# A change to a kernel

A Trainium2 kernel in Tile. Each change is traced through the code before it is run; then its result is given, and at the end why.

## The inputs

From the reference program:

~~~python
kernel_name = 'mk_adj_preln_d2_adj_256_fd6e89'
def setup_inputs(seed: int = 0):
    np.random.seed(seed)
    _w = jnp.asarray
    def _rec_inputs():
        import jax
        import jax.numpy as jnp
        _gk = jax.random.key(seed)
        x = -0.0002928 + 1 * jax.random.normal(jax.random.fold_in(_gk, 1), (16, 1024, 256), jnp.float32)
        _a = jax.random.bernoulli(jax.random.fold_in(_gk, 2), 0.0078125, (1024, 1024))
        _a = jnp.logical_or(_a, jnp.swapaxes(_a, -1, -2))
        _a = jnp.logical_or(_a, jnp.eye(1024, dtype=bool))
        _af = _a.astype(jnp.float32)
        _af = _af * jax.random.uniform(jax.random.fold_in(_gk, 3), (1024, 1024), jnp.float32, 0.05, 5.06092)
        adj = _af
        return x, adj
    x, adj = _rec_inputs()
    def _L0_gnn_setup():
        import jax, jax.numpy as jnp
        import numpy as np
        HEADS = 4
        key = jax.random.key(seed)
        k1, k2, k3 = jax.random.split(key, 3)
        B, N, C = (16, 1024, 256)
        x = jax.random.normal(k1, (B, N, C), dtype=jnp.float32)
        para = jnp.ones((1, C, 32, 32), dtype=jnp.float32)
        adj = jax.random.normal(k2, (N, N), dtype=jnp.float32)
        kv_w = jax.random.normal(k3, (C, 2 * C), dtype=jnp.float32) * 0.02
        return {'x': x, 'para': para, 'adj': adj, 'kv_w': kv_w}
    _L0_gnn_all = _L0_gnn_setup()
    _L0_gnn_in = {k: v for k, v in _L0_gnn_all.items() if k in ('para', 'kv_w', )}
    del _L0_gnn_all
    def _L1_gnn_setup():
        import jax, jax.numpy as jnp
        import numpy as np
        EPS = 1e-05
        def _batchnorm(x, gamma, beta):
            mu = jnp.mean(x, axis=0)
            var = jnp.var(x, axis=0)
            return (x - mu) * jax.lax.rsqrt(var + EPS) * gamma + beta
        key = jax.random.key(seed)
        ks = jax.random.split(key, 4)
        b, n, d, h, o = (32, 2048, 256, 512, 256)
        features = jax.random.normal(ks[0], (b, n, d), dtype=jnp.float32)
        A = jax.random.uniform(ks[1], (n, n), dtype=jnp.float32)
        lim1 = float(np.sqrt(6.0 / (d + h)))
        W1 = jax.random.uniform(ks[2], (h, d), minval=-lim1, maxval=lim1, dtype=jnp.float32)
        b1 = jnp.zeros((h,), jnp.float32)
        lim2 = float(np.sqrt(6.0 / (h + o)))
        W2 = jax.random.uniform(ks[3], (o, h), minval=-lim2, maxval=lim2, dtype=jnp.float32)
        b2 = jnp.zeros((o,), jnp.float32)
        g1 = jnp.ones((h,), jnp.float32)
        be1 = jnp.zeros((h,), jnp.float32)
        g2 = jnp.ones((o,), jnp.float32)
        be2 = jnp.zeros((o,), jnp.float32)
        return {'features': features, 'A': A, 'W1': W1, 'b1': b1, 'g1': g1, 'be1': be1, 'W2': W2, 'b2': b2, 'g2': g2, 'be2': be2}
    _L1_gnn_all = _L1_gnn_setup()
    _L1_gnn_in = {k: v for k, v in _L1_gnn_all.items() if k in ('W1', 'b1', 'g1', 'be1', 'W2', 'b2', 'g2', 'be2', )}
    del _L1_gnn_all
    return {
        "x": x,
        "adj": adj,
        "L0_gnn_para": _L0_gnn_in["para"],
        "L0_gnn_kv_w": _L0_gnn_in["kv_w"],
        "L1_gnn_W1": _L1_gnn_in["W1"],
        "L1_gnn_b1": _L1_gnn_in["b1"],
        "L1_gnn_g1": _L1_gnn_in["g1"],
        "L1_gnn_be1": _L1_gnn_in["be1"],
        "L1_gnn_W2": _L1_gnn_in["W2"],
        "L1_gnn_b2": _L1_gnn_in["b2"],
        "L1_gnn_g2": _L1_gnn_in["g2"],
        "L1_gnn_be2": _L1_gnn_in["be2"],
    }
~~~

## The kernel

This version passes the check below. Parts that the changes do not touch are left out, as marked.

~~~python
import math
from contextlib import ExitStack
import concourse.bass as bass
import concourse.tile as tile
from concourse import mybir
from concourse.bass import ts
from concourse.masks import make_identity
from concourse._compat import with_exitstack
F32 = mybir.dt.float32
AF = mybir.ActivationFunctionType
ALU = mybir.AluOpType
AX = mybir.AxisListType
PSUM = bass.MemoryType.PSUM
DRAM = bass.MemoryType.DRAM
P = 128
# ... lines 16 to 35 left out
    g2: bass.AP,
    be2: bass.AP,
    out: bass.AP,
    flag: bass.AP,
):
    nc = tc.nc
    B, N, C = x.shape
    HD = C // HEADS
    F1 = W1.shape[0]
    NC = N // P
    CC = C // P
    FC = F1 // P
    NH = N // 512
    TT = B * N // 512
    SCALE = (1.0 + 1e-06) / (math.sqrt(HD) + 1e-06)
    const = ctx.enter_context(tc.tile_pool(name="fconst", bufs=1))
# ... lines 52 to 57 stand in the diff
    make_identity(nc, ident)
    ones = const.tile([P, 32], F32, tag="ones", name="f_ones")
    nc.vector.memset(ones, 1.0)
    mhalf = const.tile([P, NC], F32, tag="mhalf", name="f_mhalf")
    nc.vector.memset(mhalf, -0.5)
    def column(src, n, name):
        t = const.tile([P, n], F32, tag=name, name=f"f_{name}")
        nc.gpsimd.dma_start(t, src.rearrange("(f p) -> p f", p=P))
        return t
    b1_t, g1_t, be1_t = column(b1, FC, "b1"), column(g1, FC, "g1"), column(be1, FC, "be1")
    b2_t, g2_t, be2_t = column(b2, CC, "b2"), column(g2, CC, "g2"), column(be2, CC, "be2")
    lasting = ctx.enter_context(tc.tile_pool(name="flasting", bufs=1))
    LASTING = ["z"] * 4 + [None] * 2 + ["w2n", "w2T"]
    st1 = const.tile([P, FC, TT, 6], F32, tag="st1", name="f_st1")
    RECS = HEADS * 512 // 32
    most = const.tile([32, RECS], F32, tag="most", name="f_most")
# ... lines 74 to 76 left out
    class BatchNorm:
# ... lines 78 to 83 left out
        def invert(self, f0, f1):
# ... lines 85 to 93 left out
            if self.offset is not None:
# ... lines 95 to 102 left out
    bn1 = BatchNorm(st1, FC, g1_t, be1_t, "bn1")
    zs = {}
    def relu_on(z, f2):
        for i in range(2):
            f = f2 + i
            nc.scalar.activation(
# ... lines 109 to 111 left out
                bias=bn1.t[:, f : f + 1],
                scale=bn1.s[:, f : f + 1],
            )
    def fetch(t, f2, z=None):
        if z is None:
            z = lasting.tile([P, 2, 512], F32, tag="z", name=f"f_z_{t}_{f2}", bufs=4)
        nc.sync.dma_start(z, z1_d[t][:, f2 : f2 + 2, :])
        return z
    def relu(t, f2):
        zs[t, f2] = fetch(t, f2)
        relu_on(zs[t, f2], f2)
    with ExitStack() as stage:
        ps_s = stage.enter_context(tc.tile_pool(name="fps_s", bufs=3, space=PSUM))
        ps_o = stage.enter_context(tc.tile_pool(name="fps_o", bufs=1, space=PSUM))
        ps_t = stage.enter_context(tc.tile_pool(name="fps_t", bufs=1, space=PSUM))
        big = stage.enter_context(tc.tile_pool(name="fbig", bufs=1))
        two = stage.enter_context(tc.tile_pool(name="ftwo", bufs=2))
        w4 = stage.enter_context(tc.tile_pool(name="fw4", bufs=5))
        pp = stage.enter_context(tc.tile_pool(name="fpp", bufs=NC))
        ow = stage.enter_context(tc.tile_pool(name="fow", bufs=1))
        small = stage.enter_context(tc.tile_pool(name="fsmall", bufs=2))
# ... lines 133 to 138 left out
        for c in range(NC):
            if LASTING[c] is None:
# ... lines 141 to 146 left out
            adj_t.append(t)
# ... lines 148 to 150 left out
        class Norm:
            def __init__(self, xt, name, sums=None):
                self.xt, self.sums = xt, sums
# ... lines 154 to 160 left out
            def stats(self, c0, c1):
                for c in range(c0, c1):
                    nc.vector.bn_stats(self.st[:, c, :], self.xt[:, c, :])
                for c in range(c0, c1):
                    nc.vector.bn_aggr(self.mv[:, c, :], self.st[:, c, :])
# ... lines 166 to 168 left out
            def relu(self, c0, c1):
                if c0 == 0:
                    nc.vector.scalar_tensor_tensor(
                        self.shift, self.mv[:, :, 0], -1.0, self.rstd, ALU.mult, ALU.mult
                    )
                    self.h = two.tile([P, NC, C], F32, tag="h", name=f"f_h_{self.name}")
                for c in range(c0, c1):
                    nc.scalar.activation(
# ... lines 177 to 179 left out
                        bias=self.shift[:, c : c + 1],
                        scale=self.rstd[:, c : c + 1],
                        accum_out=None if self.sums is None else self.sums[:, c : c + 1],
                    )
        norms, hs, sums_of, cols, rows, ws = {}, {}, {}, {}, {}, {}
        def prepare_start(b):
            sums_of[b] = small.tile([P, NC], F32, tag="sums", name=f"f_sums_{b}")
            norms[b] = Norm(xs[b], f"a{b}", sums_of[b])
            norms[b].stats(0, NC)
# ... lines 189 to 192 left out
        def prepare_row(b):
# ... lines 194 to 201 left out
            ps = ps_s.tile([P, NC, P], F32, tag="s", name=f"f_rps_{b}")
# ... lines 203 to 206 left out
            nc.scalar.copy(row, ps.rearrange("p c q -> p (c q)"))
        def weights(b, c):
            w = w4.tile([P, N], F32, tag="w4", name=f"f_w_{b}_{c}")
            nc.scalar.activation(
                w, rows[b], AF.Abs, bias=cols[b][:, c : c + 1], scale=0.5 / C
            )
            nc.scalar.activation(w, w, AF.Tanh)
            nc.vector.scalar_tensor_tensor(w, w, 1.0, adj_t[c], ALU.subtract, ALU.mult)
            ws[b, c] = w
        hTs = {}
        def turn_h(b, queue=nc.gpsimd):
            hTs[b] = []
            for d in range(CC):
                t = pp.tile([P, 4, NC, 32], F32, tag="acc", name=f"f_hQ_{b}_{d}", bufs=2)
# ... lines 221 to 224 left out
                to = pp.tile([P, N], F32, tag="p", name=f"f_hT_{b}_{d}")
# ... lines 226 to 231 left out
                hTs[b].append(to)
        def graph(b, between):
            gps = [ps_s.tile([P, N], F32, tag="s", name=f"f_gps_{b}_{d}") for d in range(CC)]
            hT = None
            para_t = []
            for c in range(NC):
                for step in between.get(c, ()):
                    step()
                if c == 5:
                    for d in range(CC):
                        t = w4.tile([P, N], F32, tag="w4", name=f"f_para_{b}_{d}")
                        nc.sync.dma_start(t, para_v[:, d, :])
                        para_t.append(t)
                w = ws.pop((b, c))
                for d in range(CC):
                    for g in range(NH):
# ... lines 248 to 256 left out
            for step in between.get(NC, ()):
# ... lines 258 to 261 left out
            for d in range(CC):
                ps = ps_s.tile([P, N], F32, tag="s", name=f"f_kps_{b}_{d}")
                for g in range(NH):
# ... lines 265 to 272 left out
                nc.scalar.copy(kT[:, d, :], ps)
                nc.vector.tensor_mul(qT[:, d, :], gps[d], para_t[d])
                nc.scalar.activation(qT[:, d, :], qT[:, d, :], AF.Relu, scale=-SCALE)
            for c4 in range(0, NC, 4):
                ps = ps_s.tile([P, 4, C], F32, tag="s", name=f"f_vps_{b}_{c4}")
# ... lines 278 to 286 left out
                nc.scalar.copy(v[:, c4 : c4 + 4, :], ps)
            return qT, kT, v
        def attention(b, qT, kT, v, hooks):
            steps = [(g, pair) for g in range(NH) for pair in range(HEADS // 2)]
            p_of, acc_of, oT_of, o_of, red_of = {}, {}, {}, {}, {}
            def scores(s, within=None):
                g, pair = steps[s]
                for m in range(NC):
                    ps = ps_s.tile([P, 2, 512], F32, tag="s", name=f"f_s_{b}_{s}_{m}")
# ... lines 296 to 304 left out
                    p = pp.tile([P, 2, 512], F32, tag="p", name=f"f_p_{b}_{s}_{m}")
                    nc.scalar.activation(p, ps, AF.Exp)
                    p_of[s, m] = p
                    if m == 1:
                        acc = pp.tile(
                            [P, 2, 512], F32, tag="acc", name=f"f_acc_{b}_{s}", bufs=2
                        )
                        nc.vector.tensor_add(acc, p_of[s, 0], p)
                        acc_of[s] = acc
# ... lines 314 to 317 left out
            def partial(s):
                g, pair = steps[s]
                t = ow.tile([P, 2, 16, 32], F32, tag="sums", name=f"f_sums_{b}_{s}")
# ... lines 321 to 328 left out
                nc.vector.tensor_reduce(red_of[g][:, pair], t, AX.X, ALU.add)
            def values(s):
                g, pair = steps[s]
                o_of[s] = ps_o.tile([P, 512], F32, tag="o", name=f"f_o_{b}_{s}")
# ... lines 333 to 342 left out
                if pair == 0:
                    oT_of[g] = ow.tile(
                        [P, HEADS // 2, 4, 4, 32], F32, tag="oT", name=f"f_oT_{b}_{g}", bufs=2
# ... lines 346 to 350 left out
            def finish(g):
                kept = {}
                def collect():
                    t = ow.tile([32, RECS, 4], F32, tag="parts", name=f"f_parts_{b}_{g}")
                    red = red_of.pop(g).rearrange("p h e j -> p (h e j)")
                    for a in range(4):
                        nc.scalar.copy(t[:, :, a], red[ts(a, 32), :])
                    kept["parts"] = t
                def invert():
                    t = small.tile([32, HEADS // 2, 2, 16], F32, tag="rec", name=f"f_rec_{b}_{g}")
                    every = t.rearrange("p h e j -> p (h e j)")
                    nc.vector.tensor_reduce(every, kept["parts"], AX.X, ALU.add)
# ... lines 363 to 365 left out
                    kept["rec"] = t
                def spread():
                    t = small.tile([P, HEADS // 2, 4, 4], F32, tag="recs", name=f"f_recs_{b}_{g}")
                    for a in range(4):
                        nc.scalar.copy(
                            t[ts(a, 32)].rearrange("p h j c -> p h c j"),
                            kept["rec"][:, :, a // 2].rearrange("p h (c j) -> p h c j", c=4),
                        )
                    kept["recs"] = t
                def scale():
                    oT = oT_of.pop(g)
                    blocks = oT.rearrange("p h j c i -> p (h j c) i")
                    nc.vector.tensor_mul(
                        blocks,
                        blocks,
                        kept["recs"]
# ... lines 382 to 385 left out
                    t = ow.tile(
                        [P, HEADS // 2, 4, 4, 32], F32, tag="att", name=f"f_att_{b}_{g}"
                    )
                    for a in range(4):
                        for j in range(4):
                            nc.sync.dma_start(
                                t[ts(j, 32), :, a].rearrange("r h c i -> r h (c i)"),
                                oT[ts(a, 32), :, j].rearrange("r h c i -> r h (c i)"),
                            )
                    kept["att"] = t
                def add():
                    here = xr[b][:, 4 * g : 4 * g + 4, :].rearrange("p c (h i) -> p c h i", i=32)
                    nc.vector.tensor_add(
                        here, here, kept["att"].rearrange("p h a c i -> p c (h a) i")
                    )
                return [collect, invert, spread, scale, add]
            first = finish(0)
            collect, invert, spread, scale, add = first
# ... lines 404 to 414 left out
            return [add] + finish(1)
        KH = NC // 2
        def block(k, j):
            return ahatT[:, KH * k : KH * (k + 1), ts(j, 512)]
        def third_tiles(b, k):
            return [
                pp.tile([P, 2, 512], F32, tag="p", name=f"f_t{k}_{b}_{i}") for i in range(KH // 2)
# ... lines 422 to 434 left out
                    nc.sync.dma_start(t_d[k][:, 2 * i : 2 * i + 2, :], made[k][i])
            return made
        def load_thirds(b):
            made = [third_tiles(b, k) for k in range(3)]
            for k in range(3):
                for i in range(KH // 2):
                    nc.sync.dma_start(made[k][i], t_d[k][:, 2 * i : 2 * i + 2, :])
            return made
        def linear1(b, h1, thirds, between):
            def a(i, k):
                return h1[:, KH * k : KH * (k + 1), ts(i, P)]
            def pair_of_sums(n):
                return pp.tile([P, 2, KH, P], F32, tag="acc", name=f"f_hs{n}_{b}", bufs=2)
            s12, s34 = pair_of_sums(1), pair_of_sums(3)
            s1, s2, s3, s4 = s12[:, 0], s12[:, 1], s34[:, 0], s34[:, 1]
            nc.vector.tensor_add(s1, a(1, 0), a(1, 1))
# ... lines 451 to 464 stand in the diff
            def resident(k, j):
                return lambda m: block(k, j)[:, m, :]
            def third(k):
                return lambda m: thirds[k][m // 2][:, m % 2, :]
            if b + 2 == B:
                spare = big.tile([P, 4, 512], F32, tag="v", name="f_u")
            else:
                spare = [
                    t[:, i]
                    for t in (
                        ow.tile([P, 2, 512], F32, tag="oT", name=f"f_u{n}_{b}", bufs=2)
                        for n in range(2)
                    )
                    for i in range(2)
                ]
            def kept(n):
                return spare[:, n] if b + 2 == B else spare[n]
# ... lines 482 to 515 stand in the diff
                ps = ps_s.tile([P, 2, 512], F32, tag="s", name=f"f_zps_{t}_{f2}")
                z = w4.tile([P, 2, 512], F32, tag="w4", name=f"f_z1_{t}_{f2}")
                for i in range(2):
                    f = f2 + i
                    for d in range(CC):
                        nc.tensor.matmul(
                            ps[:, i, :],
                            w1T[:, d, ts(f, P)],
                            aggT[:, d, :],
                            start=(d == 0),
                            stop=(d == CC - 1),
# ... lines 527 to 547 stand in the diff
                for g in range(NH):
                    linear1_out(b, g, agg[g], [0])
                bn1.invert(0, 2)
                bn1.affine(0, 2)
                linear1_out(b, 0, agg[0], [2])
                relu_on(zs[0, 0], 0)
# ... lines 554 to 560 stand in the diff
            xr[b] = load_x(b)
        def arrive(b):
            if b < B:
                xs[b] = load_x(b)
        ahatT = big.tile([P, NC, N], F32, tag="ahatT", name="f_ahatT")
        ROW = P // NC
        def columns(i):
            view = ahatT.rearrange("p m (i q) -> p m i q", i=NC)
            return view[:, :, :, ROW * i : ROW * (i + 1)]
        def as_columns(nodes):
            return nodes.rearrange("p (q i) -> p i q", i=NC)
        deg = small.tile([P, NC], F32, tag="deg", name="f_deg", bufs=1)
        rsum = small.tile([P, NC], F32, tag="rsum", name="f_rsum", bufs=1)
        diag = small.tile([P, NC], F32, tag="diag", name="f_diag", bufs=1)
        dinv = small.tile([P, NC], F32, tag="dinv", name="f_dinv", bufs=1)
        drow = []
        def turn_adj(i, copy):
            ps = ps_s.tile([P, NC, P], F32, tag="s", name=f"f_adjps_{i}")
            for m in range(NC):
                nc.tensor.transpose(ps[:, m, :], adj_t[i][:, ts(m, P)], ident)
            copy(columns(i), ps.rearrange("p m (q i) -> p m i q", i=NC))
        def unused(name):
            return pp.tile([P, N], F32, tag="p", name=f"f_unused_{name}")
# ... lines 584 to 591 left out
        def diagonal():
# ... lines 593 to 597 left out
            nc.vector.tensor_reduce(diag, on, AX.X, ALU.add)
# ... lines 599 to 602 left out
        def roots_row():
            t = pp.tile([P, N], F32, tag="p", name="f_drow")
            ps = ps_s.tile([P, NC, P], F32, tag="s", name="f_drowps")
            for c in range(NC):
                nc.tensor.transpose(ps[:, c, :], dinv[:, c : c + 1].to_broadcast([P, P]), ident)
            nc.scalar.copy(
# ... lines 609 to 611 left out
            drow.append(t)
        def scale_adj(m):
            nc.vector.scalar_tensor_tensor(
                ahatT[:, m, :], ahatT[:, m, :], dinv[:, m : m + 1], drow[0], ALU.mult, ALU.mult
            )
        def turned(src, n, k, name):
            ps = ps_s.tile([P, k, n, P], F32, tag="s", name=f"f_{name}ps")
# ... lines 619 to 622 left out
        with tc.manual_schedule(engines={ENG.PE, ENG.Activation, ENG.DVE, ENG.Pool, ENG.SP}):
            prepare_start(0)
            for i in range(2):
                turn_adj(i, nc.scalar.copy)
# ... lines 627 to 629 left out
                turn_adj(i, nc.vector.tensor_copy)
            prepare_row(0)
            weights(0, 0)
            for i in range(4, 6):
                turn_adj(i, nc.vector.tensor_copy)
            weights(0, 1)
            w1n = w4.tile([P, FC, C], F32, tag="w4", name="f_w1n")
            nc.sync.dma_start(w1n, W1.rearrange("(f p) d -> p f d", p=P))
            w1T = big.tile([P, CC, F1], F32, tag="w1T", name="f_w1T")
            def turn_w1():
                nc.scalar.copy(w1T.rearrange("p d f -> p (d f)"), turned(w1n, FC, CC, "w1"))
            qkv = graph(
                0,
                {
                    0: [lambda: weights(0, 2), lambda: turn_h(0, nc.sync)],
                    1: [lambda: weights(0, 3), lambda: turn_adj(6, nc.scalar.copy)],
# ... lines 646 to 652 stand in the diff
            )
            prepare_row(1)
            diagonal()
            for b in range(B):
                hooks = {}
                if b + 1 < B:
                    for c in range(2):
                        hooks.setdefault(c, []).append(lambda c=c: weights(b + 1, c))
                    if b == 0:
                        for m in range(NC):
                            hooks.setdefault(m // 2, []).append(lambda m=m: column_sums(m))
                        hooks[3].append(roots)
                else:
                    w2n = lasting.tile([P, CC, F1], F32, tag="w2n", name="f_w2n")
                    nc.sync.dma_start(w2n, W2.rearrange("(c p) f -> p c f", p=P))
                left = attention(b, *qkv, hooks)
                def more(c):
                    return lambda: weights(b + 1, c)
                norm = Norm(xr[b], f"b{b}")
                between = {
                    0: [
                        lambda: turn_h(b + 1), more(2), left[0], left[1], left[2], more(3),
                        left[3], left[4], more(4),
                    ],
                    1: [more(5)],
                    2: [more(6), lambda: norm.stats(0, 4)],
                    3: [more(7)],
                    4: [left[5], lambda: norm.stats(4, NC), norm.invert],
# ... lines 681 to 684 left out
                if b == 0:
                    scale = [lambda m=m: scale_adj(m) for m in range(NC)]
                    between[3].insert(0, roots_row)
                    between[4] = scale[:3] + between[4] + [scale[3]]
                if b + 1 < B:
                    if 0 < b < B - 2:
                        thirds = load_thirds(b)
                    qkv = graph(b + 1, between)
                    if b == 0:
                        for step in scale[4:]:
                            step()
                        thirds = make_thirds(b)
                if b + 2 < B:
                    linear1_all(
                        b,
                        norm.h,
                        thirds,
# ... lines 702 to 705 left out
                elif b + 1 < B:
                    kept_h = norm.h
                    again(b + 1)
                else:
                    w2T = lasting.tile([P, FC, C], F32, tag="w2T", name="f_w2T")
                    def first():
                        norm.stats(0, 4)
                        left[3]()
                        left[4]()
                    def second():
                        pass
                    def third():
                        left[5]()
                        norm.stats(4, NC)
                        norm.invert()
                        nc.scalar.copy(
                            w2T.rearrange("p f c -> p (f c)"), turned(w2n, CC, FC, "w2")
                        )
                        norm.relu(0, NC)
                        leave(b)
                    for step in left[:3]:
                        step()
                    thirds = load_thirds(b)
                    def nothing():
                        pass
                    linear1_all(b - 1, kept_h, thirds, first, second, third)
                    linear1_all(b, norm.h, thirds, nothing, nothing, nothing)
    with ExitStack() as stage:
        big = stage.enter_context(tc.tile_pool(name="fbig2", bufs=1))
        io = stage.enter_context(tc.tile_pool(name="fio", bufs=NH * (AHEAD - 2)))
        xts = {}
        def load_x1(b, pool=None, tag="x1", bufs=None):
            xts[b] = []
            for h in range(NH):
                t = (pool or io).tile([P, NC // NH, C], F32, tag=tag, name=f"f_x1t_{b}_{h}", bufs=bufs)
                nc.sync.dma_start(t, x1_d[b].rearrange("(p h i) d -> p h i d", h=NH, p=P)[:, h])
                xts[b].append(t)
        st2 = big.tile([P, CC, TT, 6], F32, tag="st2", name="f_st2")
        with tc.manual_schedule(engines={ENG.PE, ENG.Activation, ENG.DVE, ENG.Pool, ENG.SP}):
            bn1.affine(FC - 2, FC)
            z2 = big.tile([P, CC, B - 1, N], F32, tag="z2", name="f_z2")
# ... lines 747 to 750 left out
            def product(ps, t, c, f2):
                for f in range(f2, f2 + 2):
                    nc.tensor.matmul(
                        ps,
                        w2T[:, f, ts(c, P)],
                        zs[t, f2][:, f - f2, :],
                        start=(f == 0),
                        stop=(f == FC - 1),
                    )
            def place(t, c):
                b, g = divmod(t, NH)
                return z2[:, c, b, ts(g, 512)]
            def stats(t, c):
                nc.vector.bn_stats(st2[:, c, t, :], place(t, c))
            sums = lasting.tile([P, 4, 2, P], F32, tag="w2n", name="f_w2s")
            a = lambda i, k: w2T[:, 2 * k : 2 * k + 2, ts(i, P)]
            def weight_sums():
                nc.vector.tensor_add(sums[:, 0], a(1, 0), a(1, 1))
                nc.vector.tensor_sub(sums[:, 1], sums[:, 0], a(0, 0))
                nc.vector.tensor_sub(sums[:, 2], a(0, 0), a(1, 0))
                nc.vector.tensor_sub(sums[:, 3], a(0, 1), sums[:, 1])
            class Pair:
# ... lines 773 to 776 left out
                def load(self):
                    p = self.p
                    t0, t1 = self.t
                    def new(name):
                        return io.tile([P, 2, 512], F32, tag="x1", name=f"f_z{name}_{p}")
                    self.t2, self.t3 = new("t2"), new("t3")
                    self.b[0, 0] = fetch(t0, 0, new("b11"))
                    self.b[1, 0] = fetch(t0, 2)
                    self.b[0, 1] = fetch(t1, 0, new("b12"))
                    self.b[1, 1] = fetch(t1, 2, new("b22"))
                    self.t4 = new("t4")
                def relu(self, k, j):
                    relu_on(self.b[k, j], 2 * k)
                def sums13(self):
                    nc.vector.tensor_sub(self.t3, self.b[1, 1], self.b[0, 1])
                    nc.vector.tensor_sub(self.b[0, 1], self.b[0, 1], self.b[0, 0])
                    self.t1 = self.b[0, 1]
                def sums24(self):
                    nc.vector.tensor_sub(self.t2, self.b[1, 1], self.t1)
                    nc.vector.tensor_sub(self.t4, self.b[1, 0], self.t2)
                def mult(self, ps, left, right, start=False):
                    for m in range(2):
                        nc.tensor.matmul(
                            ps,
                            left[:, m, :],
                            right[:, m, :],
                            start=start and m == 0,
                            stop=(m == 1),
                            skip_group_check=not start,
                        )
                def keep(self, j, c):
                    nc.scalar.copy(place(self.t[j], c), self.x)
                def add(self, j, c, ps):
                    nc.vector.tensor_add(place(self.t[j], c), place(self.t[j], c), ps)
                def m1(self):
                    self.x = bank(f"f_zx_{self.p}")
                    self.mult(self.x, a(0, 0), self.b[0, 0], True)
                def m2(self):
                    ps = bank(f"f_zm2_{self.p}")
                    self.mult(ps, a(0, 1), self.b[1, 0], True)
                    self.add(0, 0, ps)
                def m6(self):
                    self.mult(self.x, sums[:, 1], self.t2)
                def m7(self):
                    self.m = bank(f"f_zm7_{self.p}")
                    self.mult(self.m, sums[:, 2], self.t3, True)
                def m5(self):
                    self.mult(self.x, sums[:, 0], self.t1)
                def m3(self):
                    self.mult(self.x, sums[:, 3], self.b[1, 1])
                def m4(self):
                    self.mult(self.m, a(1, 1), self.t4)
                def out(self, j):
                    self.add(j, 1, self.m)
# ... lines 831 to 843 left out
            def plain(t, ps, f2):
                for c in range(CC):
                    product(ps[c], t, c, f2)
            def plain_out(t, ps):
                for c in range(CC):
                    nc.vector.tensor_copy(place(t, c), ps[c])
                    stats(t, c)
            SEVEN = range(1, B - 3)
            rest = range(2 * SEVEN[-1] + 2, TT - 2)
            def fetch_all(t):
                for f2 in range(0, FC, 2):
                    z = io.tile([P, 2, 512], F32, tag="x1", name=f"f_zz_{t}_{f2}")
                    zs[t, f2] = fetch(t, f2, z)
            def relu_all(t):
                for f2 in range(0, FC, 2):
                    relu_on(zs[t, f2], f2)
# ... lines 860 to 868 left out
            first = pairs[SEVEN[0]]
            first.load()
            for k, j in ((0, 0), (0, 1), (1, 1), (1, 0)):
                first.relu(k, j)
            pairs[SEVEN[1]].load()
            first.sums13()
            first.sums24()
            for t in range(2):
                plain_out(t, begun[t])
            first.m1()
            first.keep(0, 0)
            for p in SEVEN:
# ... lines 881 to 883 left out
                now.m2()
                stats(now.t[0], 0)
# ... lines 886 to 888 left out
                now.m6()
                now.keep(0, 1)
                now.m7()
# ... lines 892 to 894 left out
                now.m5()
                now.keep(1, 1)
                if soon:
                    soon.sums13()
                    soon.m1()
                    soon.keep(0, 0)
                else:
                    for t in rest:
                        fetch_all(t)
                    for t in range(TT - 2, TT):
                        for f2 in range(0, FC, 2):
                            zs[t, f2] = fetch(t, f2)
# ... lines 907 to 912 left out
                now.m3()
# ... lines 914 to 916 left out
                now.m4()
                now.out(0)
                for t, c in ((now.t[1], 1), (now.t[1], 0), (now.t[0], 1)):
                    stats(t, c)
# ... lines 921 to 936 left out
            last = {}
            for t in range(TT - 2, TT):
                relu_all(t)
            for c in range(CC):
                for t in range(TT - 2, TT):
                    ps = ps_last.tile([P, 512], F32, tag="last", name=f"f_z2ps_{t}_{c}")
                    product(ps, t, c, 0)
                    product(ps, t, c, 2)
                    nc.vector.bn_stats(st2[:, c, t, :], ps)
                    last[t % 2, c] = ps
# ... lines 947 to 951 left out
            def finish(b, c, i0, i1):
                s, t = bn2.s[:, c : c + 1], bn2.t[:, c : c + 1]
                def scaled(out, src):
                    if c == 0:
                        nc.scalar.activation(out, src, AF.Identity, bias=t, scale=s)
                    else:
                        nc.vector.tensor_scalar(out, src, s, t, ALU.mult, ALU.add)
                if b + 1 < B:
# ... lines 960 to 962 left out
                else:
# ... lines 964 to 966 left out
                    for g in range(NH):
                        scaled(ready[b, c][:, ts(g, 512)], last[g, c])
            for b in range(B):
# ... lines 970 to 972 left out
                for i0 in range(0, NC, 4):
# ... lines 974 to 981 left out
                    outs.append(ps)
                if b + 1 < B:
# ... lines 984 to 989 left out
                if b + AHEAD < B:
# ... lines 991 to 1032 left out
):
    nc = tc.nc
    B, N, C = x.shape
# ... lines 1036 to 1039 left out
    FC = F1 // P
    NH = N // 512
    TT = B * N // 512
    SCALE = (1.0 + 1e-06) / (math.sqrt(HD) + 1e-06)
    const = ctx.enter_context(tc.tile_pool(name="const", bufs=1))
    dram = ctx.enter_context(tc.tile_pool(name="dram", bufs=1, space=DRAM))
    ps_s = ctx.enter_context(tc.tile_pool(name="ps_s", bufs=2, space=PSUM))
    ps_t = ctx.enter_context(tc.tile_pool(name="ps_t", bufs=2, space=PSUM))
    ps_o = ctx.enter_context(tc.tile_pool(name="ps_o", bufs=2, space=PSUM))
    x1_d = [dram.tile([P, NC, C], F32, tag=f"x1_{b}", name=f"x1_{b}") for b in range(B)]
    z1_d = [dram.tile([P, FC, 512], F32, tag=f"z1_{t}", name=f"z1_{t}") for t in range(TT)]
# ... lines 1051 to 1060 left out
    b1_t, g1_t, be1_t = column(b1, FC, "b1"), column(g1, FC, "g1"), column(be1, FC, "be1")
    b2_t, g2_t, be2_t = column(b2, CC, "b2"), column(g2, CC, "g2"), column(be2, CC, "be2")
    st1 = const.tile([P, FC, TT, 6], F32, tag="st1", name="st1")
# ... lines 1064 to 1078 left out
    with ExitStack() as stage:
        big = stage.enter_context(tc.tile_pool(name="big", bufs=1))
        two = stage.enter_context(tc.tile_pool(name="two", bufs=2))
        w4 = stage.enter_context(tc.tile_pool(name="w4", bufs=3))
        pp = stage.enter_context(tc.tile_pool(name="pp", bufs=8))
        ptp = stage.enter_context(tc.tile_pool(name="ptp", bufs=3))
        small = stage.enter_context(tc.tile_pool(name="small", bufs=3))
# ... lines 1086 to 1097 left out
        w1n = w4.tile([P, FC, C], F32, tag="w4", name="w1n")
        nc.sync.dma_start(w1n, W1.rearrange("(f p) d -> p f d", p=P))
        w1T = big.tile([P, CC, F1], F32, tag="w1T", name="w1T")
        for d in range(CC):
            ps = ps_t.tile([P, FC, P], F32, tag="t", name=f"w1ps_{d}")
            for f in range(FC):
                nc.tensor.transpose(ps[:, f, :], w1n[:, f, ts(d, P)], ident)
            nc.vector.tensor_copy(w1T[:, d, :], ps.rearrange("p f q -> p (f q)"))
        def layernorm_relu(xt, name, sums=None):
            st = small.tile([P, NC, 6], F32, tag="ln_st", name=f"st_{name}")
            mv = small.tile([P, NC, 2], F32, tag="ln_mv", name=f"mv_{name}")
            for c in range(NC):
                nc.vector.bn_stats(st[:, c, :], xt[:, c, :])
# ... lines 1111 to 1117 left out
            nc.vector.scalar_tensor_tensor(shift, mv[:, :, 0], -1.0, rstd, ALU.mult, ALU.mult)
            h = two.tile([P, NC, C], F32, tag="h", name=f"h_{name}")
            for c in range(NC):
                nc.scalar.activation(
# ... lines 1122 to 1124 left out
                    bias=shift[:, c : c + 1],
                    scale=rstd[:, c : c + 1],
                    accum_out=None if sums is None else sums[:, c : c + 1],
                )
            return h
        def prepare(b, xt):
            sums = small.tile([P, NC], F32, tag="sums", name=f"sums_{b}")
            h = layernorm_relu(xt, f"a{b}", sums)
            col = small.tile([P, NC], F32, tag="col", name=f"col_{b}")
            nc.vector.tensor_scalar_mul(col, sums, -0.5 / C)
            hT = big.tile([P, CC, N], F32, tag="hT", name=f"hT_{b}")
            for d in range(CC):
                for g in range(NH):
                    ps = ps_t.tile([P, 4, P], F32, tag="t", name=f"hps_{b}_{d}_{g}")
# ... lines 1139 to 1142 left out
            for g in range(NH):
                ps = ps_t.tile([P, 512], F32, tag="t", name=f"rps_{b}_{g}")
# ... lines 1145 to 1148 left out
                nc.scalar.copy(row[:, ts(g, 512)], ps)
            return h, hT, row, col
        def graph(b, h, hT, row, col):
            gps = [ps_s.tile([P, N], F32, tag="s", name=f"gps_{b}_{d}") for d in range(CC)]
            for c in range(NC):
                w = w4.tile([P, N], F32, tag="w4", name=f"w_{b}_{c}")
# ... lines 1155 to 1199 left out
        def scores(b, pair, quarter, j, qT, kT, group):
            c = 2 * quarter + j
            for e in range(2):
# ... lines 1203 to 1217 left out
                nc.scalar.activation(
# ... lines 1219 to 1221 left out
                    bias=group["nmax"][:, i : i + 1],
# ... lines 1223 to 1255 left out
        def add_to_x(group, xt):
            b, pair, quarter = group["id"]
            oT = ptp.tile([P, 2 * P], F32, tag="oT", name=f"oT_{b}_{pair}_{quarter}", bufs=2)
# ... lines 1259 to 1275 left out
        def linear1(b, h1):
            for g in range(NH):
                aggT = w4.tile([P, CC, 512], F32, tag="w4", name=f"aggT_{b}_{g}")
                for d in range(CC):
                    ps = ps_t.tile([P, 512], F32, tag="t", name=f"aps_{b}_{g}_{d}")
                    for m in range(NC):
                        nc.tensor.matmul(
                            ps,
                            h1[:, m, ts(d, P)],
                            ahatT[:, m, ts(g, 512)],
                            start=(m == 0),
                            stop=(m == NC - 1),
                        )
                    nc.vector.tensor_copy(aggT[:, d, :], ps)
                t = NH * b + g
                for f2 in range(0, FC, 2):
                    z = w4.tile([P, 2, 512], F32, tag="w4", name=f"z1_{t}_{f2}")
                    for i in range(2):
                        f = f2 + i
                        ps = ps_t.tile([P, 512], F32, tag="t", name=f"zps_{t}_{f}")
                        for d in range(CC):
                            nc.tensor.matmul(
                                ps,
                                w1T[:, d, ts(f, P)],
                                aggT[:, d, :],
                                start=(d == 0),
                                stop=(d == CC - 1),
                            )
                        nc.scalar.activation(z[:, i, :], ps, AF.Identity, bias=b1_t[:, f : f + 1])
                        nc.vector.bn_stats(st1[:, f, t, :], z[:, i, :])
                    nc.gpsimd.dma_start(z1_d[t][:, f2 : f2 + 2, :], z)
# ... lines 1307 to 1321 left out
            on = small.tile([P, P], F32, tag="on", name=f"on_{m}", bufs=1)
# ... lines 1323 to 1328 left out
        drow = w4.tile([P, N], F32, tag="w4", name="drow")
# ... lines 1330 to 1333 left out
                on = small.tile([P, P], F32, tag="on", name=f"on2_{c}", bufs=1)
# ... lines 1335 to 1341 left out
        h1 = None
        for b in range(B):
# ... lines 1344 to 1351 left out
            for n, (pair, quarter) in enumerate(todo):
                group = {
                    "id": (b, pair, quarter),
                    "nmax": small.tile([P, 4], F32, tag="nmax", name=f"nmax_{b}_{n}"),
                    "sums": small.tile([P, 4], F32, tag="psum", name=f"psum_{b}_{n}"),
# ... lines 1357 to 1372 left out
            h1 = layernorm_relu(xt, f"b{b}")
        linear1(B - 1, h1)
    with ExitStack() as stage:
        big = stage.enter_context(tc.tile_pool(name="big2", bufs=1))
# ... lines 1377 to 1380 left out
        for f2 in range(0, FC, 2):
# ... lines 1382 to 1390 left out
        s1, t1 = batchnorm_affine(st1, FC, g1_t, be1_t, "bn1")
# ... lines 1392 to 1407 left out
        s2, t2 = batchnorm_affine(st2, CC, g2_t, be2_t, "bn2")
        for t in range(TT):
# ... lines 1410 to 1412 left out
            for c in range(CC):
                nc.scalar.activation(
# ... lines 1415 to 1417 left out
                    bias=t2[:, c : c + 1],
# ... lines 1419 to 1433 left out
def kernel(**inputs):
# ... lines 1435 to 1441 left out
    for name in _INS:
        a = _np.ascontiguousarray(inputs[name])
        arrays[f"in_{name}_dram"] = a
        args.append(nc.dram_tensor(f"in_{name}_dram", a.shape, _mybir.dt.from_np(a.dtype), kind="ExternalInput").ap())
    for i, (shape, dtype) in enumerate(_OUTS):
        dt = _mybir.dt.from_np(_np.dtype(dtype))
        args.append(nc.dram_tensor(f"out_{i}_dram", shape, dt, kind="ExternalOutput").ap())
# ... lines 1449 to 1453 left out
~~~

## The check

Each version is built for the chip and then run in the instruction-level simulator with its race detector on. The run must end, and the outputs must be finite and agree with the reference within bounds. A version can fail by a data race, a semaphore race, a deadlock, NaN or inf, wrong values, a read of memory that it has not written, or a refusal by the build. The simulator fills memory that was never written with NaN and refuses most reads of bytes that still belong to an earlier tile. Tile gives a tile its slot at its first write; tiles of one tag take their slots in the order in which the code first writes them, while other ready work may be reordered; a deadlock over slots is found when the kernel is built.

## Change 1, to the kernel above

~~~diff
--- before.py
+++ after.py
@@ -52,6 +52,7 @@
     dram = ctx.enter_context(tc.tile_pool(name="fdram", bufs=1, space=DRAM))
     x1_d = [dram.tile([N, C], F32, tag=f"fx1_{b}", name=f"fx1_{b}") for b in range(B)]
     row_d = [dram.tile([N], F32, tag=f"frow_{b}", name=f"frow_{b}") for b in range(B)]
+    w1s_d = dram.tile([P, 4, FC * P // 2], F32, tag="fw1s", name="fw1s")
     t_d = [dram.tile([P, 4, 512], F32, tag=f"ft_{k}", name=f"ft_{k}") for k in range(3)]
     z1_d = [dram.tile([P, FC, 512], F32, tag=f"fz1_{t}", name=f"fz1_{t}") for t in range(TT)]
     ident = const.tile([P, P], F32, tag="ident", name="f_ident")
@@ -451,14 +452,15 @@
             nc.vector.tensor_sub(s2, s1, a(0, 0))
             nc.vector.tensor_sub(s3, a(0, 0), a(1, 0))
             nc.vector.tensor_sub(s4, a(0, 1), s2)
-            def product(ps, left, right):
+            def product(ps, left, right, more=False):
                 for m in range(KH):
                     nc.tensor.matmul(
                         ps,
                         left[:, m, :],
                         right(m),
-                        start=(m == 0),
+                        start=not more and m == 0,
                         stop=(m == KH - 1),
+                        skip_group_check=more,
                     )
             def new(n):
                 return ps_s.tile([P, 512], F32, tag="s", name=f"f_aps{n}_{b}")
@@ -482,34 +484,119 @@
             agg = [
                 w4.tile([P, CC, 512], F32, tag="w4", name=f"f_aggT_{b}_{g}") for g in range(NH)
             ]
-            m1 = new(1)
-            product(m1, a(0, 0), resident(0, 0))
-            u1 = kept(1)
-            nc.scalar.copy(u1, m1)
-            m2 = new(2)
-            product(m2, a(0, 1), resident(1, 0))
-            nc.vector.tensor_add(agg[0][:, 0, :], u1, m2)
-            m6 = new(6)
-            product(m6, s2, third(0))
-            u2 = kept(2)
-            nc.vector.tensor_add(u2, u1, m6)
+            ps, sum_ps = new(2), new(1)
+            product(sum_ps, a(0, 0), resident(0, 0))
+            u1, u2, u3 = kept(1), kept(2), kept(3)
+            nc.scalar.copy(u1, sum_ps)
+            product(ps, a(0, 1), resident(1, 0))
+            nc.vector.tensor_add(agg[0][:, 0, :], u1, ps)
+            product(sum_ps, s2, third(0), True)
+            nc.scalar.copy(u2, sum_ps)
             between[0]()
             m7 = new(7)
             product(m7, s3, third(1))
-            u3 = kept(3)
-            nc.vector.tensor_add(u3, u2, m7)
+            nc.vector.tensor_add(u2, u2, m7)
             between[1]()
-            m5 = new(5)
-            product(m5, s1, resident(0, 1))
-            nc.vector.tensor_add(agg[1][:, 1, :], u3, m5)
-            nc.vector.tensor_add(u2, u2, m5)
+            product(sum_ps, s1, resident(0, 1), True)
+            nc.scalar.copy(u3, sum_ps)
+            nc.vector.tensor_add(agg[1][:, 1, :], u3, m7)
             m4 = new(4)
             product(m4, a(1, 1), third(2))
-            nc.vector.tensor_sub(agg[0][:, 1, :], u3, m4)
-            m3 = new(3)
-            product(m3, s4, resident(1, 1))
-            nc.vector.tensor_add(agg[1][:, 0, :], u2, m3)
-            between[2](agg)
+            nc.vector.tensor_sub(agg[0][:, 1, :], u2, m4)
+            product(sum_ps, s4, resident(1, 1), True)
+            nc.scalar.copy(agg[1][:, 0, :], sum_ps)
+            between[2](agg, spare[:, 0:2] if b + 2 == B else None)
+        FH = FC // 2
+        def w1_part(i, k):
+            return w1T[:, k, ts(i, FH * P)]
+        def make_w1_sums():
+            t = pp.tile([P, 4, FH * P], F32, tag="p", name="f_w1s")
+            s1, s2, s3, s4 = (t[:, n, :] for n in range(4))
+            nc.vector.tensor_add(s1, w1_part(1, 0), w1_part(1, 1))
+            nc.vector.tensor_sub(s2, s1, w1_part(0, 0))
+            nc.vector.tensor_sub(s3, w1_part(0, 0), w1_part(1, 0))
+            nc.vector.tensor_sub(s4, w1_part(0, 1), s2)
+            nc.sync.dma_start(w1s_d, t)
+        def load_w1_sums(b):
+            t = pp.tile([P, 4, FH * P], F32, tag="p", name=f"f_w1s_{b}")
+            nc.sync.dma_start(t, w1s_d)
+            return t
+        def linear1_seven(b, agg, sums, up, middle):
+            t23 = pp.tile([P, 2, 512], F32, tag="p", name=f"f_zt23_{b}")
+            t4 = pp.tile([P, 2, 512], F32, tag="acc", name=f"f_zt4_{b}", bufs=2)
+            t2, t3, t4 = t23[:, 0], t23[:, 1], t4[:, 0]
+            part = lambda k, j: agg[j][:, k, :]
+            nc.vector.tensor_sub(t3, part(1, 1), part(0, 1))
+            nc.vector.tensor_sub(part(0, 1), part(0, 1), part(0, 0))
+            t1 = part(0, 1)
+            nc.vector.tensor_sub(t2, part(1, 1), t1)
+            nc.vector.tensor_sub(t4, part(1, 0), t2)
+            def mult(ps, left, right, more=False):
+                for i in range(FH):
+                    nc.tensor.matmul(
+                        ps[i],
+                        left[:, ts(i, P)],
+                        right,
+                        start=not more,
+                        stop=True,
+                        skip_group_check=more,
+                    )
+            def new(n):
+                return ps_s.tile([P, FH, 512], F32, tag="s", name=f"f_zps{n}_{b}")
+            def both(ps):
+                return [ps[:, i, :] for i in range(FH)]
+            c = {
+                (i, j): w4.tile([P, FH, 512], F32, tag="w4", name=f"f_z1_{b}_{i}{j}")
+                for i, j in ((0, 0), (1, 0), (1, 1), (0, 1))
+            }
+            def biased(i, j, ps):
+                for n in range(FH):
+                    f = FH * i + n
+                    nc.scalar.activation(
+                        c[i, j][:, n, :], ps[:, n, :], AF.Identity, bias=b1_t[:, f : f + 1]
+                    )
+            def add_biased(i, j, ps):
+                for n in range(FH):
+                    f = FH * i + n
+                    nc.vector.scalar_tensor_tensor(
+                        c[i, j][:, n, :], ps[n], b1_t[:, f : f + 1], up[:, n, :], ALU.add, ALU.add
+                    )
+            def store(i, j):
+                nc.sync.dma_start(z1_d[NH * b + j][:, FH * i : FH * (i + 1), :], c[i, j])
+            def stats(i, j):
+                for n in range(FH):
+                    nc.vector.bn_stats(st1[:, FH * i + n, NH * b + j, :], c[i, j][:, n, :])
+            m2, sum_ps = new(2), new(1)
+            mult(both(sum_ps), w1_part(0, 0), part(0, 0))
+            biased(0, 0, sum_ps)
+            mult(both(m2), w1_part(0, 1), part(1, 0))
+            nc.vector.tensor_add(c[0, 0], c[0, 0], m2)
+            store(0, 0)
+            stats(0, 0)
+            m7 = new(7)
+            mult(both(m7), sums[:, 2], t3)
+            mult(both(sum_ps), sums[:, 1], t2, True)
+            biased(1, 0, sum_ps)
+            middle()
+            m4 = new(4)
+            mult(both(m4), w1_part(1, 1), t4)
+            nc.vector.tensor_add(c[1, 0], c[1, 0], m7)
+            nc.vector.tensor_add(c[1, 0], c[1, 0], m4)
+            store(1, 0)
+            mult(both(sum_ps), sums[:, 0], t1, True)
+            nc.scalar.copy(up, sum_ps)
+            stats(1, 0)
+            add_biased(1, 1, both(m7))
+            store(1, 1)
+            m3 = [
+                ps_t.tile([P, 512], F32, tag="t", name=f"f_zps3a_{b}"),
+                ps_o.tile([P, 512], F32, tag="o", name=f"f_zps3b_{b}"),
+            ]
+            mult(m3, sums[:, 3], part(1, 1))
+            add_biased(0, 1, m3)
+            store(0, 1)
+            stats(1, 1)
+            stats(0, 1)
         def linear1_out(b, g, aggT, parts=range(0, FC, 2)):
             t = NH * b + g
             for f2 in parts:
@@ -527,21 +614,23 @@
                         )
                 for i in range(2):
                     f = f2 + i
-                    if g + 1 == NH and f2 + 2 == FC and b + 1 < B:
-                        nc.vector.tensor_scalar_add(z[:, i, :], ps[:, i, :], b1_t[:, f : f + 1])
-                    else:
-                        nc.scalar.activation(
-                            z[:, i, :], ps[:, i, :], AF.Identity, bias=b1_t[:, f : f + 1]
-                        )
+                    nc.scalar.activation(
+                        z[:, i, :], ps[:, i, :], AF.Identity, bias=b1_t[:, f : f + 1]
+                    )
                 for i in range(2):
                     nc.vector.bn_stats(st1[:, f2 + i, t, :], z[:, i, :])
                 nc.sync.dma_start(z1_d[t][:, f2 : f2 + 2, :], z)
         def linear1_all(b, h1, thirds, early, late, last):
-            def second(agg):
-                linear1_out(b, 0, agg[0])
-                last()
-                linear1_out(b, 1, agg[1])
-            def very_last(agg):
+            sums = []
+            def first():
+                early()
+                if b + 1 < B:
+                    sums.append(load_w1_sums(b))
+            def second(agg, up):
+                if up is None:
+                    up = ow.tile([P, 2, 512], F32, tag="oT", name=f"f_u4_{b}", bufs=2)
+                linear1_seven(b, agg, sums[0], up, last)
+            def very_last(agg, up):
                 for f2 in range(0, FC, 2):
                     for t in range(2):
                         zs[t, f2] = fetch(t, f2)
@@ -554,7 +643,7 @@
                 linear1_out(b, 1, agg[1], [2])
                 bn1.invert(2, 4)
                 relu_on(zs[1, 0], 0)
-            linear1(b, h1, thirds, [early, late, second if b + 1 < B else very_last])
+            linear1(b, h1, thirds, [first, late, second if b + 1 < B else very_last])
         def leave(b):
             nc.sync.dma_start(x1_d[b].rearrange("(c p) d -> p c d", p=P), xr[b])
         def again(b):
@@ -646,7 +735,7 @@
                     2: [turn_w1, lambda: weights(0, 4), lambda: prepare_start(1)],
                     3: [lambda: weights(0, 5), lambda: turn_adj(7, nc.scalar.copy)],
                     4: [lambda: weights(0, 6), lambda: prepare_end(1), lambda: again(0)],
-                    5: [lambda: weights(0, 7)],
+                    5: [lambda: weights(0, 7), make_w1_sums],
                     7: [lambda m=m: row_sums(m) for m in range(4)],
                     8: [lambda m=m: row_sums(m) for m in range(4, NC)],
                 },
~~~

### Trace

1. The hunks in order.
- H1: DRAM tile `w1s_d` [128,4,256].
- H2: `product` gains `more` (no start, `skip_group_check`).
- H3: `linear1` keeps one running `sum_ps` (tag "s", 3 slots). New `make_w1_sums`, `load_w1_sums` (tag "p", 8 slots), `linear1_seven` (tags "p", "acc", "w4", "s", "t", "o").
- H4: the bias in `linear1_out` always runs on ScalarE.
- H5: `first` loads the sums; `second` calls `linear1_seven`, with `up` from tag "oT" or `spare[:, 0:2]`.
- H6: `first` is passed as `between[0]`.
- H7: `make_w1_sums` runs at c=5 of `graph(0)`.

2. Algebra of `linear1`. Old values: u1=m1, u2=m1+m6, u3=u2+m7. `agg[1][:,1]`=m1+m6+m7+m5, `agg[0][:,1]`=m1+m6+m7−m4, `agg[1][:,0]`=m1+m6+m5+m3.
New values: `sum_ps`=m1, copied to u1; `agg[0][:,0]`=m1+m2. Then `sum_ps`=m1+m6, copied to u2, and u2+=m7. Then `sum_ps`=m1+m6+m5, copied to u3, so `agg[1][:,1]`=u3+m7, equal to the old value. `agg[0][:,1]`=u2−m4, equal. Finally `sum_ps`+=m3 goes to `agg[1][:,0]`, equal. All four agree.

3. Do the `more` products add or overwrite? `start=not more and m == 0` parses as (not more) and (m==0). The first product of `sum_ps` starts at m=0 and writes 128×512, so its bits are set. The Trainium skill, "PSUM — Partial Sum Buffer", states that the last-matmul flag changes nothing, that a start clears only its own bank, and that a synchronised read in mid-group is allowed. It warns that a second start in the same bank overwrites silently. `ps`, `m7` and `m4` are separate live tiles in other slots, so no start touches the bank of `sum_ps`. In `mult`, `ps[i]` is `ps[:, i, :]` of [128,2,512] fp32: 2 KiB each, one bank per i, so the start at i=1 leaves the bits of i=0 alone. Every `more` product accumulates.

4. Algebra of `linear1_seven`. FC=4, FH=2. `w1_part(i,k)` is [128,256]; A_ik and B_kj=`agg[j][:,k]`. Sums: s1=A10+A11, s2=s1−A00, s3=A00−A10, s4=A01−s2. t3=B11−B01 is written before B01 is overwritten with t1=B01−B00; both run on VectorE on a tracked tile. t2=B11−B01+B00, t4=B10−t2.
- c00=A00B00+A01B10+bias. Correct.
- c10=m1+s2t2+s3t3+A11t4. The A00 terms: B00−t2+t3=0. The A10 terms: t2−t3=B00. The A11 terms: t2+t4=B10. Correct.
- up=m1+s2t2+s1t1; c11=up+m7. A00: 0. A10: t2+t1−t3=B01. A11: t2+t1=B11. Correct.
- c01=up+s4B11. A00: B00−t2+B11=B01. A01: B11. A10 and A11: t2+t1−B11=0. Correct.
`up` carries no bias, and `add_biased` adds `b1_t[:, f]` once with f=2i+n. `store` goes to tile 2b+j, features 2i..2i+1; `stats` fills st1 for f=0..3 and t=2b, 2b+1, after the last add of each c.

5. Tag "s", 3 slots, in `linear1`. First writes: `sum_ps` (A), `ps` (B), m7 (C), m4. `ps` is freed by its add into `agg[0][:,0]`, which precedes m4 and needs nothing later, so m4 takes B. At most three are live, against one or two before. The hooks `between[0]` and `between[1]` run with `sum_ps` held, then `sum_ps` and m7: one slot is still free. For b<14 the hook bodies (lines 702 to 705) are left out. For b=14 `first` runs `norm.stats`, `left[3]`, `left[4]` (scale, add), with no PSUM tile.

6. Tag "s" in `linear1_seven`. The outer `sum_ps`, m7, m4 are all read out before `between[2]`. Inner `sum_ps`, m2 (freed by the add into c00), m7. `middle()` runs with two held; for b=14 it calls `turned(w2n, ...)`, one "s" tile, freed by its `nc.scalar.copy` into w2T. m4 follows into the same free slot. m3 avoids "s" by using `ps_t` and `ps_o`. Banks: 3×2+1+1=8, and each m3 tile is [128,512], one bank, the size that `o_of` has already. PSUM tiles are padded to a bank, and 2 KiB is one bank.

7. Tag "w4", 5 slots. `agg[0]`, `agg[1]` are live, then c00, c10, c11 make five. c01 is first written by `add_biased(0, 1, m3)`. Can a slot be free by then? c00's readers `store(0, 0)` and `stats(0, 0)` are issued earlier and depend on nothing later, and `agg[0]` is last read by m4 through t4's source and by `mult(..., part(0, 0))`. A slot is free. For b<14 `middle` is left out; when it runs only agg0, agg1, c00, c10 exist, and c00 is already releasable, a load no higher than agg0, agg1 and two z tiles plus one. The `ws` tiles of `graph` are popped by c=7 and those for the next batch come in `attention`, later.

8. Tag "p", 8 slots. `thirds`: 3×2=6 tiles, plus the sums from `first` = 7. third(0) is freed after m6, third(1) after m7, third(2) after m4, so `t23` finds room for b<14. For b=14 the thirds stay for b=15: 6+sums+`t23`=8, exactly the pool. Does another "p" tile fall inside? `third()` holds `left[5]`, norm steps, `turned`, `leave`; the printed bodies take no "p" tile, and `hTs` were consumed in `graph(15)`. Eight suffices. For b=0, `drow` is last read by `scale[4:]` before `make_thirds`. At c=5 of `graph(0)`, two `hT` tiles plus `f_w1s` are far below eight. The tile is 4×256×4=4096 bytes, the existing slot size.

9. Tag "acc", 2 slots. s12 is last read at m5, s34 at the final product, both before `t4` is written. `t4` is read by m4 after `middle()`, leaving one slot; `turn_h(b+1)` ran earlier in `graph`. No cycle shows.

10. Tag "oT", 2 slots, and `up`. For b<14, tile u0 holds kept(0..1), tile u1 holds kept(2..3); both are written (u1 copy, u2 copy) and finished before `between[2]`, so `f_u4` gets a slot at `nc.scalar.copy(up, sum_ps)`, which writes all [128,2,512] before `add_biased` reads. For b=14, `oT_of[1]` is live until `left` scale for g=1 in `middle`, which is why `spare` sits in tag "v"; `up=spare[:, 0:2]` overwrites u1 after its read, and is written before use. For b=15, `very_last` ignores `up` and `sums`.

11. `w1s_d`. Writer: `nc.sync.dma_start(w1s_d, t)` at c=5, after `turn_w1` at c=2 wrote `w1T`. Reader: `load_w1_sums(b)`, b=0..14, later in program order. The Trainium skill, "DMA: Bandwidth & Descriptors", warns that one queue does not order two DMAs; the order comes from the dependency on the pool tile `w1s_d`, written whole under that name before the first load. All four planes of `t` are written.

12. Operands. `scalar_tensor_tensor(c, ps[n], b1_t, up, ...)` has one PSUM tensor, one SBUF tensor, an SBUF pointer scalar, all from partition 0. Each `tensor_add` has one PSUM input at most. PSUM reads by ScalarE of `sum_ps` and by VectorE of m2, m7 fall on different tiles. H4 only removes the VectorE branch and keeps the ScalarE form beside it. Rounding grows slightly in fp32, small against any bound of this kind.

13. Weighing. No fault follows from the printed lines. The possible ones are a slot deadlock in "s", "p" or "w4" through the unseen hooks, each counted as fitting, "p" exactly at b=14. The riskiest new access is the accumulation onto `sum_ps` across its ScalarE reads, closed by `start=not more` on a bank no other live tile shares. The forecast is a pass.

Verdict before the run: it passes the check (chance of passing: 77 in 100).

### Result

The version passed the check. It also gave the right result on a Trainium2 chip.

## Why change 1 passed

A near version deadlocked:

~~~text
DeadlockException: Deadlock detected!
Tile f_zt4_14_11269 (needed by I-11273, InstTensorTensor from kernel.py::534) is waiting for a slot of tag 'p' of pool 'fpp' (bufs=8); all of that tag's slots are held by f_t0_15_0_11174, f_t0_15_1_11175, f_t1_15_0_11176, f_t1_15_1_11177, f_t2_15_0_11178, f_t2_15_1_11179, f_w1s_14_11243, f_zt23_14_11268.
Tile f_w2ps_11308 (needed by I-11309, InstMatmult from kernel.py::711) is waiting for a slot of tag 's' of pool 'fps_s' (bufs=3); all of that tag's slots are held by f_zps1_14_11279, f_zps2_14_11278, f_zps7_14_11290.
If the tiles on a line above must be live at the same time, raise bufs= for their tag or give some of them another tag.
[cut]
~~~

From that version to this one:

~~~diff
--- before.py
+++ after.py
@@ -523,7 +523,6 @@
             return t
         def linear1_seven(b, agg, sums, up, middle):
-            t23, t4 = (
-                pp.tile([P, 2, 512], F32, tag="p", name=f"f_zt{n}_{b}") for n in (23, 4)
-            )
+            t23 = pp.tile([P, 2, 512], F32, tag="p", name=f"f_zt23_{b}")
+            t4 = pp.tile([P, 2, 512], F32, tag="acc", name=f"f_zt4_{b}", bufs=2)
             t2, t3, t4 = t23[:, 0], t23[:, 1], t4[:, 0]
             part = lambda k, j: agg[j][:, k, :]
~~~

The tightest place was tag "p" of pool `fpp` (`bufs=NC`, 8 slots) at b=14. In the last trip `thirds = load_thirds(b)` loads 3×2=6 tiles, named `f_t0_15_0` to `f_t2_15_1`. They serve both `linear1_all(b - 1, kept_h, thirds, ...)` and `linear1_all(b, norm.h, thirds, ...)`, so they stay held through b=14. `f_w1s_14` and `f_zt23_14` make 8.

The line that keeps it right is `t4 = pp.tile([P, 2, 512], F32, tag="acc", name=f"f_zt4_{b}", bufs=2)`. Tag "acc" has room, because `s12` and `s34` have their last reads in `linear1`'s products, before `between[2]`.

The near version put `t4` on "p" as a ninth tile. The message lists those eight holders and has `f_zt4_14_11269` waiting. The thirds are freed only in the b=15 call, which stands behind the blocked subtraction. `f_zt23_14` cannot be freed first, because the blocked `nc.vector.tensor_sub(t4, part(1, 0), t2)` itself reads `t2` from it. `f_w1s_14` is last read by `mult(m3, sums[:, 3], part(1, 1))`, which comes after the m4 product that needs `t4`. The second message line is likely a consequence: `f_zps2_14` is freed by the add into `c[0, 0]`, queued on VectorE behind the blocked subtraction, so `f_w2ps` finds "s" full.

The rule comes from the message: tiles of a tag live together must not exceed `bufs`. The build found this deadlock, so no program existed.

The trace in hindsight. Step 8 decided it: "6+sums+`t23`=8, exactly the pool" at b=14, and step 9 placed `t4` on "acc". The near version's message names the same eight holders. Steps 5 and 10 misread `left`, which is `[add] + finish(1)`. `left[3]` and `left[4]` are `spread` and `scale`, not scale and add as step 5 says. The `scale` for g=1, the last use of `oT_of[1]`, therefore runs in `first`, not in `middle` as step 10 says; `middle` runs `left[5]`, the `add`. Step 7 misnamed the last read of `agg[0]`: m4 reads only `t4`, and the last read in program order is `mult(both(m2), w1_part(0, 1), part(1, 0))`. None of these slips changes the outcome.

Steps 5, 6 and 7 rested on left-out lines: the hook bodies for b<14 and the body of `turned`. Steps 8 and 9 counted printed bodies only. The pass settles that tags "s", "p", "w4", "acc" and "oT" build without deadlock. It also settles the algebra of steps 2 and 4 within the check's bounds. The right result on the chip supports step 3's accumulation onto `sum_ps` across ScalarE reads.

To carry over. When a change adds scratch tiles to a shared pool tag, count the live tiles of that tag on the special trips too, such as one where `thirds` are held across two calls, and compare the count with `bufs`.
